# Early clearing of the spare DRAM rows, and a re-split of the scan-coefficient work between VectorE and GpSimd

A Trainium2 kernel in raw Bass, reviewed for correctness before it was run.

## The reference

~~~python
import numpy as np
import jax
import jax.numpy as jnp
def _softmax(x, axis=-1):
    return jax.nn.softmax(x, axis=axis)
def _gelu(x):
    return jax.nn.gelu(x, approximate=True)
def _silu(x):
    return jax.nn.silu(x)
def _sigmoid(x):
    return jax.nn.sigmoid(x)
def _layernorm(x, axis=-1, eps=1e-05):
    m = jnp.mean(x, axis=axis, keepdims=True)
    v = jnp.var(x, axis=axis, keepdims=True)
    return (x - m) / jnp.sqrt(v + eps)
def _scatter_add(tgt, idx, src, axis=0):
    return tgt.at[idx].add(src)
def _segment_sum(src, seg, n):
    return jax.ops.segment_sum(src, seg, n)
kernel_name = 'mk_vit_tower_cls_d1_tok_img1024_r4_d1f42b'
def setup_inputs(seed: int=0):
    np.random.seed(seed)
    _w = jnp.asarray
    def _rec_inputs():
        import jax
        import jax.numpy as jnp
        _rk = jax.random.key(seed)
        x = -0.00016672 + 0.999947 * jax.random.normal(jax.random.fold_in(_rk, 1), (64, 3, 96, 96), jnp.float32)
        cls_tok = 0.02 * jax.random.normal(jax.random.fold_in(_rk, 5), (1, 1, 256), jnp.float32)
        return (x, cls_tok)
    x, cls_tok = _rec_inputs()
    def _L0_tok_setup():
        import jax, jax.numpy as jnp
        import numpy as np
        PATCH = 16
        EPS = 1e-05
        def _patchify(x, p):
            B, C, H, W = x.shape
            hp, wp = (H // p, W // p)
            x = x.reshape(B, C, hp, p, wp, p)
            x = x.transpose(0, 2, 4, 1, 3, 5)
            return x.reshape(B, hp * wp, C * p * p)
        key = jax.random.key(seed)
        ks = jax.random.split(key, 6)
        B, C, H = (64, 3, 96)
        E = 256
        P = PATCH
        N = (H // P) ** 2
        D = C * P * P
        x = jax.random.normal(ks[0], (B, C, H, H), dtype=jnp.float32)
        W = jax.random.normal(ks[1], (D, E), dtype=jnp.float32) * (1.0 / np.sqrt(D))
        b = jnp.zeros((E,), dtype=jnp.float32)
        cls_token = jax.random.normal(ks[2], (1, 1, E), dtype=jnp.float32) * 0.02
        pos_embedding = jax.random.normal(ks[3], (1, N + 1, E), dtype=jnp.float32) * 0.02
        gamma = jnp.ones((E,), dtype=jnp.float32)
        beta = jnp.zeros((E,), dtype=jnp.float32)
        return {'x': x, 'W': W, 'b': b, 'cls_token': cls_token, 'pos_embedding': pos_embedding, 'gamma': gamma, 'beta': beta}
    _L0_tok_all = _L0_tok_setup()
    _L0_tok_in = {k: v for k, v in _L0_tok_all.items() if k in ('W', 'b', 'cls_token', 'pos_embedding', 'gamma', 'beta')}
    del _L0_tok_all
    def _L0_attn_setup():
        import jax, jax.numpy as jnp
        import numpy as np
        import math
        from jax import lax
        EPS = 1e-06
        def _layernorm(x, scale, bias):
            mu = jnp.mean(x, axis=-1, keepdims=True)
            var = jnp.var(x, axis=-1, keepdims=True)
            return (x - mu) * lax.rsqrt(var + EPS) * scale + bias
        def _rmsnorm(x, scale):
            ms = jnp.mean(x * x, axis=-1, keepdims=True)
            return x * lax.rsqrt(ms + EPS) * scale
        def _apply_rope(x, phi):
            half = x.shape[-1] // 2
            x_r, x_i = (x[..., :half], x[..., half:])
            c, s = (jnp.cos(phi), jnp.sin(phi))
            return jnp.concatenate([x_r * c - x_i * s, x_r * s + x_i * c], axis=-1)
        def _ssd_trapezoidal_scan(x_heads, B_ssm, C_ssm, dt, A, lam):
            a = jnp.exp(A[None, None, :] * dt)
            Bb, L, H, P = x_heads.shape
            N = B_ssm.shape[-1]
            xs = (jnp.moveaxis(x_heads, 1, 0), jnp.moveaxis(B_ssm, 1, 0), jnp.moveaxis(C_ssm, 1, 0), jnp.moveaxis(a, 1, 0), jnp.moveaxis(dt, 1, 0), jnp.moveaxis(lam, 1, 0))
            h0 = jnp.zeros((Bb, H, P, N), x_heads.dtype)
            def step(carry, inp):
                h, prev_Bx = carry
                x_t, B_t, C_t, a_t, dt_t, lam_t = inp
                Bx = jnp.einsum('bhp,bn->bhpn', x_t, B_t)
                ae = a_t[:, :, None, None]
                dte = dt_t[:, :, None, None]
                le = lam_t[:, :, None, None]
                h = ae * h + dte * (le * Bx + (1.0 - le) * ae * prev_Bx)
                y = jnp.einsum('bhpn,bn->bhp', h, C_t)
                return ((h, Bx), y)
            _, ys = lax.scan(step, (h0, jnp.zeros_like(h0)), xs)
            return jnp.moveaxis(ys, 0, 1)
        D_MODEL, D_STATE, N_HEADS, EXPAND = (256, 64, 16, 2)
        D_INNER = D_MODEL * EXPAND
        HEAD_DIM = D_INNER // N_HEADS
        PROJ = D_INNER + D_INNER + D_STATE + D_STATE + N_HEADS + N_HEADS
        key = jax.random.key(seed)
        ks = jax.random.split(key, 6)
        u = jax.random.normal(ks[0], (4, 1024, D_MODEL), dtype=jnp.float32)
        in_proj_w = jax.random.normal(ks[1], (D_MODEL, PROJ), dtype=jnp.float32) * D_MODEL ** (-0.5)
        A_log = jnp.log(jnp.arange(1, N_HEADS + 1, dtype=jnp.float32))
        uu = jax.random.uniform(ks[2], (N_HEADS,), dtype=jnp.float32, minval=math.log(0.001), maxval=math.log(0.1))
        dt_vals = jnp.clip(jnp.exp(uu), 0.0001)
        dt_bias = dt_vals + jnp.log(-jnp.expm1(-dt_vals))
        theta_w = jax.random.normal(ks[3], (D_MODEL, D_STATE // 2), dtype=jnp.float32) * 0.01
        out_proj_w = jax.random.normal(ks[4], (D_INNER, D_MODEL), dtype=jnp.float32) * D_INNER ** (-0.5)
        return {'u': u, 'norm_scale': jnp.ones((D_MODEL,), jnp.float32), 'norm_bias': jnp.zeros((D_MODEL,), jnp.float32), 'in_proj_w': in_proj_w, 'A_log': A_log, 'dt_bias': dt_bias, 'bcB_scale': jnp.ones((D_STATE,), jnp.float32), 'bcC_scale': jnp.ones((D_STATE,), jnp.float32), 'B_bias': jnp.zeros((D_STATE,), jnp.float32), 'C_bias': jnp.zeros((D_STATE,), jnp.float32), 'theta_w': theta_w, 'D': jnp.ones((N_HEADS,), jnp.float32), 'out_proj_w': out_proj_w}
    _L0_attn_all = _L0_attn_setup()
    _L0_attn_in = {k: v for k, v in _L0_attn_all.items() if k in ('norm_scale', 'norm_bias', 'in_proj_w', 'A_log', 'dt_bias', 'bcB_scale', 'bcC_scale', 'B_bias', 'C_bias', 'theta_w', 'D', 'out_proj_w')}
    del _L0_attn_all
    def _L0_ffn_setup():
        import jax, jax.numpy as jnp
        import numpy as np
        TOP_K = 2
        key = jax.random.key(seed)
        k1, k2, k3, k4 = jax.random.split(key, 4)
        B, S, H, I, E = (2, 512, 256, 1024, 8)
        return {'hidden_states': jax.random.normal(k1, (B, S, H), jnp.float32), 'gate_w': jax.random.normal(k2, (E, H), jnp.float32) * 0.02, 'gate_up_proj': jax.random.normal(k3, (E, 2 * I, H), jnp.float32) * 0.02, 'down_proj': jax.random.normal(k4, (E, H, I), jnp.float32) * 0.02}
    _L0_ffn_all = _L0_ffn_setup()
    _L0_ffn_in = {k: v for k, v in _L0_ffn_all.items() if k in ('gate_w', 'gate_up_proj', 'down_proj')}
    del _L0_ffn_all
    return {'x': x, 'cls_tok': cls_tok, 'L0_tok_W': _L0_tok_in['W'], 'L0_tok_b': _L0_tok_in['b'], 'L0_tok_cls_token': _L0_tok_in['cls_token'], 'L0_tok_pos_embedding': _L0_tok_in['pos_embedding'], 'L0_tok_gamma': _L0_tok_in['gamma'], 'L0_tok_beta': _L0_tok_in['beta'], 'L0_attn_norm_scale': _L0_attn_in['norm_scale'], 'L0_attn_norm_bias': _L0_attn_in['norm_bias'], 'L0_attn_in_proj_w': _L0_attn_in['in_proj_w'], 'L0_attn_A_log': _L0_attn_in['A_log'], 'L0_attn_dt_bias': _L0_attn_in['dt_bias'], 'L0_attn_bcB_scale': _L0_attn_in['bcB_scale'], 'L0_attn_bcC_scale': _L0_attn_in['bcC_scale'], 'L0_attn_B_bias': _L0_attn_in['B_bias'], 'L0_attn_C_bias': _L0_attn_in['C_bias'], 'L0_attn_theta_w': _L0_attn_in['theta_w'], 'L0_attn_D': _L0_attn_in['D'], 'L0_attn_out_proj_w': _L0_attn_in['out_proj_w'], 'L0_ffn_gate_w': _L0_ffn_in['gate_w'], 'L0_ffn_gate_up_proj': _L0_ffn_in['gate_up_proj'], 'L0_ffn_down_proj': _L0_ffn_in['down_proj']}
def reference(x, cls_tok, L0_tok_W, L0_tok_b, L0_tok_cls_token, L0_tok_pos_embedding, L0_tok_gamma, L0_tok_beta, L0_attn_norm_scale, L0_attn_norm_bias, L0_attn_in_proj_w, L0_attn_A_log, L0_attn_dt_bias, L0_attn_bcB_scale, L0_attn_bcC_scale, L0_attn_B_bias, L0_attn_C_bias, L0_attn_theta_w, L0_attn_D, L0_attn_out_proj_w, L0_ffn_gate_w, L0_ffn_gate_up_proj, L0_ffn_down_proj):
    import jax
    import jax.numpy as jnp
    def _L0_tok_ref(x, W, b, cls_token, pos_embedding, gamma, beta):
        import jax, jax.numpy as jnp
        import numpy as np
        PATCH = 16
        EPS = 1e-05
        def _patchify(x, p):
            B, C, H, W = x.shape
            hp, wp = (H // p, W // p)
            x = x.reshape(B, C, hp, p, wp, p)
            x = x.transpose(0, 2, 4, 1, 3, 5)
            return x.reshape(B, hp * wp, C * p * p)
        B = x.shape[0]
        patches = _patchify(x, PATCH)
        tok = jnp.einsum('bnd,de->bne', patches, W) + b
        cls = jnp.broadcast_to(cls_token, (B, 1, tok.shape[-1]))
        h = jnp.concatenate([cls, tok], axis=1) + pos_embedding
        mu = jnp.mean(h, axis=-1, keepdims=True)
        var = jnp.mean(jnp.square(h - mu), axis=-1, keepdims=True)
        out = (h - mu) * jax.lax.rsqrt(var + EPS) * gamma + beta
        return out
    def _L0_attn_ref(u, norm_scale, norm_bias, in_proj_w, A_log, dt_bias, bcB_scale, bcC_scale, B_bias, C_bias, theta_w, D, out_proj_w):
        import jax, jax.numpy as jnp
        import numpy as np
        import math
        from jax import lax
        EPS = 1e-06
        def _layernorm(x, scale, bias):
            mu = jnp.mean(x, axis=-1, keepdims=True)
            var = jnp.var(x, axis=-1, keepdims=True)
            return (x - mu) * lax.rsqrt(var + EPS) * scale + bias
        def _rmsnorm(x, scale):
            ms = jnp.mean(x * x, axis=-1, keepdims=True)
            return x * lax.rsqrt(ms + EPS) * scale
        def _apply_rope(x, phi):
            half = x.shape[-1] // 2
            x_r, x_i = (x[..., :half], x[..., half:])
            c, s = (jnp.cos(phi), jnp.sin(phi))
            return jnp.concatenate([x_r * c - x_i * s, x_r * s + x_i * c], axis=-1)
        def _ssd_trapezoidal_scan(x_heads, B_ssm, C_ssm, dt, A, lam):
            a = jnp.exp(A[None, None, :] * dt)
            Bb, L, H, P = x_heads.shape
            N = B_ssm.shape[-1]
            xs = (jnp.moveaxis(x_heads, 1, 0), jnp.moveaxis(B_ssm, 1, 0), jnp.moveaxis(C_ssm, 1, 0), jnp.moveaxis(a, 1, 0), jnp.moveaxis(dt, 1, 0), jnp.moveaxis(lam, 1, 0))
            h0 = jnp.zeros((Bb, H, P, N), x_heads.dtype)
            def step(carry, inp):
                h, prev_Bx = carry
                x_t, B_t, C_t, a_t, dt_t, lam_t = inp
                Bx = jnp.einsum('bhp,bn->bhpn', x_t, B_t)
                ae = a_t[:, :, None, None]
                dte = dt_t[:, :, None, None]
                le = lam_t[:, :, None, None]
                h = ae * h + dte * (le * Bx + (1.0 - le) * ae * prev_Bx)
                y = jnp.einsum('bhpn,bn->bhp', h, C_t)
                return ((h, Bx), y)
            _, ys = lax.scan(step, (h0, jnp.zeros_like(h0)), xs)
            return jnp.moveaxis(ys, 0, 1)
        D_MODEL, D_STATE, N_HEADS, EXPAND = (256, 64, 16, 2)
        D_INNER = D_MODEL * EXPAND
        HEAD_DIM = D_INNER // N_HEADS
        PROJ = D_INNER + D_INNER + D_STATE + D_STATE + N_HEADS + N_HEADS
        residual = u
        x_in = _layernorm(u, norm_scale, norm_bias)
        proj = x_in @ in_proj_w
        i = 0
        x = proj[..., i:i + D_INNER]
        i += D_INNER
        z = proj[..., i:i + D_INNER]
        i += D_INNER
        B_raw = proj[..., i:i + D_STATE]
        i += D_STATE
        C_raw = proj[..., i:i + D_STATE]
        i += D_STATE
        dt_raw = proj[..., i:i + N_HEADS]
        i += N_HEADS
        lam_raw = proj[..., i:i + N_HEADS]
        A = -jnp.exp(A_log)
        dt = jax.nn.softplus(dt_raw + dt_bias)
        lam = jax.nn.sigmoid(lam_raw)
        B_ssm = _rmsnorm(B_raw, bcB_scale) + B_bias
        C_ssm = _rmsnorm(C_raw, bcC_scale) + C_bias
        theta = u @ theta_w
        dt_scalar = jnp.mean(dt, axis=-1, keepdims=True)
        phi = jnp.cumsum(dt_scalar.astype(jnp.float32) * theta.astype(jnp.float32), axis=1).astype(B_ssm.dtype)
        B_ssm = _apply_rope(B_ssm, phi)
        C_ssm = _apply_rope(C_ssm, phi)
        x = jax.nn.silu(x)
        x_heads = x.reshape(*x.shape[:-1], N_HEADS, HEAD_DIM)
        y_heads = _ssd_trapezoidal_scan(x_heads, B_ssm, C_ssm, dt, A, lam)
        y_heads = y_heads + x_heads * D[None, None, :, None]
        y = y_heads.reshape(*y_heads.shape[:-2], D_INNER) * jax.nn.silu(z)
        y = y @ out_proj_w
        return y + residual
    def _L0_ffn_ref(hidden_states, gate_w, gate_up_proj, down_proj):
        import jax, jax.numpy as jnp
        import numpy as np
        TOP_K = 2
        B, S, H = hidden_states.shape
        E = gate_w.shape[0]
        x = hidden_states.reshape(-1, H)
        T = x.shape[0]
        probs = jax.nn.softmax(x @ gate_w.T, axis=-1)
        w, idx = jax.lax.top_k(probs, TOP_K)
        w = w / jnp.sum(w, axis=-1, keepdims=True)
        combine = jnp.zeros((T, E), x.dtype).at[jnp.arange(T)[:, None], idx].add(w)
        def step(acc, inputs):
            gup, dn, ce = inputs
            g, u = jnp.split(x @ gup.T, 2, axis=-1)
            acc = acc + ce[:, None] * (jax.nn.silu(g) * u @ dn.T)
            return (acc, None)
        out, _ = jax.lax.scan(step, jnp.zeros_like(x), (gate_up_proj, down_proj, combine.T))
        return out.reshape(B, S, H)
    h = _L0_tok_ref(x, L0_tok_W, L0_tok_b, L0_tok_cls_token, L0_tok_pos_embedding, L0_tok_gamma, L0_tok_beta)
    h = jnp.concatenate([jnp.broadcast_to(cls_tok, (h.shape[0], 1, h.shape[2])), h], axis=1)
    h = h + _L0_attn_ref(_layernorm(h, axis=-1), L0_attn_norm_scale, L0_attn_norm_bias, L0_attn_in_proj_w, L0_attn_A_log, L0_attn_dt_bias, L0_attn_bcB_scale, L0_attn_bcC_scale, L0_attn_B_bias, L0_attn_C_bias, L0_attn_theta_w, L0_attn_D, L0_attn_out_proj_w)
    h = h + _L0_ffn_ref(_layernorm(h, axis=-1), L0_ffn_gate_w, L0_ffn_gate_up_proj, L0_ffn_down_proj)
    return h
_drawn_inputs = setup_inputs
def setup_inputs(seed=0):
    import zlib
    import numpy as np
    out = dict(_drawn_inputs(seed))
    spreads = {'L0_tok_b': (0.0, 0.1),
     'L0_tok_gamma': (1.0, 0.2),
     'L0_tok_beta': (0.0, 0.1),
     'L0_attn_norm_scale': (1.0, 0.2),
     'L0_attn_norm_bias': (0.0, 0.1),
     'L0_attn_bcB_scale': (1.0, 0.2),
     'L0_attn_bcC_scale': (1.0, 0.2),
     'L0_attn_B_bias': (0.0, 0.33),
     'L0_attn_C_bias': (0.0, 0.438),
     'L0_attn_D': (1.0, 0.2)}
    factors = {'L0_attn_theta_w': 8.0,
     'L0_ffn_gate_w': 5.792,
     'L0_ffn_gate_up_proj': 4.936,
     'L0_ffn_down_proj': 4.953}
    for name, (base, spread) in spreads.items():
        noise = np.random.default_rng([zlib.crc32(name.encode()), seed]).standard_normal(out[name].shape)
        drawn = base * np.exp(spread * noise) if base else spread * noise
        out[name] = jnp.asarray(drawn.astype(out[name].dtype))
    for name, factor in factors.items():
        out[name] = (out[name] * factor).astype(out[name].dtype)
    return out
~~~

## The kernel before

This version passed the check below.

Parts that the change does not touch are left out, as marked.

~~~python
import concourse.bass as bass
from concourse import mybir
from concourse.alu_op_type import AluOpType as ALU
from contextlib import ExitStack
import numpy as np
BATCH, CH, IMG, PATCH = 64, 3, 96, 16
E = 256
HP = IMG // PATCH
NP = HP * HP
D = CH * PATCH * PATCH
L = NP + 2
G3 = 3
R = G3 * L
NT = -(-BATCH // G3)
LAST = (BATCH - G3 * (NT - 1)) * L
TOK = BATCH * L
INNER, STATE, HEADS = 512, 64, 16
HD = INNER // HEADS
HALF = STATE // 2
SMALL = 2 * STATE + 2 * HEADS + HALF
PROJ = 2 * INNER + 2 * STATE + 2 * HEADS
DC, KC, YC = D // 128, E // 128, INNER // 128
NE, FF = 8, 1024
FC = FF // 128
HFF = FF // 2
ST = TOK * 2 // 128 + NE - 1
STP = ST + ST % 2
RECW = E + NE
CW = E
ACC = TOK + 128
WEXP = KC * 2 * FF + FC * E
TURNS = 12
EARLY = 1
SLOTS = 3
PIECES = 2 * NT
PIECE = -(-NE * WEXP // PIECES)
OFF_GU, OFF_DN = 0, KC * 2 * FF
PRODUCTS = [(0, 0), (0, 1), (1, 0)]
f32, i32, f32r = mybir.dt.float32, mybir.dt.int32, mybir.dt.float32r
ACT = mybir.ActivationFunctionType
AX = mybir.AxisListType
TWO_PI = 2.0 * np.pi
MAGIC = 1.5 * 2.0 ** 23
PI_HI = float(np.float32(6.28125))
PI_MD = float(np.float32(TWO_PI - 6.28125))
PI_LO = float(TWO_PI - 6.28125 - np.float32(TWO_PI - 6.28125))
PI_IN = 3.1415925
CONST = {}
def constants():
# ... lines 50 to 52 left out
    parts = [
# ... lines 54 to 63 left out
        ("raw", (k % L == 0)[:, None]),
        ("valid", (np.arange(NT)[None, :] * R + k[:, None] < TOK)),
        ("far", (np.arange(NT)[None, :] * R + k[:, None] >= TOK) * -1000.0),
        ("rowid1", np.arange(NT)[None, :] * R + k[:, None] + 1),
        ("spare1", (TOK + k + 1)[:, None]),
        ("lanes", np.broadcast_to(k[None, :], (128, 128))),
        ("carry", np.broadcast_to((np.arange(NT) != 0)[None, None, :], (128, NE, NT)).reshape(128, -1)),
        ("carry8", np.broadcast_to((np.arange(NE) != 0)[None, :], (128, NE))),
        ("by128", np.broadcast_to(np.array([-1] + [128 * i for i in range(1, TOK // 128)])[None, :], (128, TOK // 128))),
        ("tiles", np.broadcast_to(np.arange(STP)[None, :], (128, STP))),
        ("experts", np.broadcast_to(np.arange(NE)[None, :], (128, NE))),
# ... lines 75 to 84 left out
CONSTS = constants()
def program(nc, patches, base_a, base_b, gammas, betas, w_tok, w_in, w_theta, norm_cols, head_rows,
            bc_rows, w_out, w_gate, w_experts, consts, out):
    rec = nc.dram_tensor("records", (ACC, RECW), f32, kind="Internal").ap()
    acc = nc.dram_tensor("accumulator", (ACC, E), f32, kind="Internal").ap()
    parts = [nc.dram_tensor("weights_" + n, (128, PIECES * PIECE), f32, kind="Internal").ap() for n in ("high", "low")]
    with ExitStack() as top:
        def sb(ctx, name, shape, dt=f32):
            return ctx.enter_context(nc.sbuf_tensor(name, shape, dt))
        def sems(names):
            return {n: top.enter_context(nc.semaphore(n)) for n in names.split()}
        ps = top.enter_context(nc.psum_tensor("ps", [128, 8, 512], f32))
# ... lines 97 to 105 left out
        with ExitStack() as mid:
            keep = dict(
                xz=sb(mid, "xz", [128, NT, 2 * INNER]),
                rot=sb(mid, "rot", [128, NT, 2, STATE]), loga=sb(mid, "loga", [128, NT, HEADS]),
                coef=sb(mid, "coef", [128, NT, HEADS]), diag=sb(mid, "diag", [128, NT, HEADS]))
            cut = dict(sems("whole_in0 whole_in1 high_ok low_ok high_out0 high_out1 low_out0 low_out1"),
                       whole=sb(mid, "whole_piece", [128, 2, PIECE]), high=sb(mid, "high_piece", [128, 2, PIECE], f32r))
            with ExitStack() as first:
                small = sb(first, "small", [128, NT, SMALL])
                hr = sb(first, "hr", [128, 3, HEADS])
                with ExitStack() as ctx:
                    embed_and_project(nc, ctx, sb, sems, ps, cst, c, keep, small, cut, parts, w_experts, rec, acc, patches,
                                      base_a, base_b, gammas, betas, w_tok, w_in, w_theta, norm_cols, bc_rows, consts,
                                      hr, head_rows)
                with ExitStack() as ctx:
                    scan_coefficients(nc, ctx, sb, sems, ps, c, keep, small, hr)
            with ExitStack() as ctx:
                mix_tokens(nc, ctx, sb, sems, ps, c, keep, cut, parts, w_experts, rec, logits, acc, w_out, w_gate)
        with ExitStack() as ctx:
            wts = sb(ctx, "wts", [128, SLOTS, 2 * WEXP], f32r)
            wload = sems("wdma0 wdma1 w_ready")
            with ExitStack() as inner:
                route(nc, inner, sb, sems, ps, c, logits, slot_row, tab, upto_e, onehot, rec, wts, wload, parts)
            experts(nc, ctx, sb, sems, ps, c, slot_row, tab, upto_e, onehot, rec, acc, wts, wload, parts, out)
def lag(eng, sem, i, n):
    if not isinstance(i, int) or i >= n:
# ... lines 132 to 169 left out
def embed_and_project(nc, ctx, sb, sems, ps, cst, c, keep, small, cut, parts, w_experts, rec, acc, patches,
# ... lines 171 to 174 left out
    wi = sb(ctx, "wi", [128, KC, PROJ])
    wth = sb(ctx, "wth", [128, KC, HALF])
    base = sb(ctx, "base", [128, E])
    gam = sb(ctx, "gam", [128, E])
    bet = sb(ctx, "bet", [128, E])
    ncol = sb(ctx, "ncol", [128, 2, KC])
    bcr = sb(ctx, "bcr", [128, 4, STATE])
    pre = sb(ctx, "pre", [128, E])
    hid = sb(ctx, "hid", [128, 2, E])
    hu = sb(ctx, "hu", [128, 2, E])
    ux = sb(ctx, "ux", [128, 2, 2, E])
    xt = sb(ctx, "xt", [128, 2, 4, R])
    bcw = sb(ctx, "bcw", [128, 2, STATE])
    junk = sb(ctx, "junk", [128, 2, STATE])
    st = sb(ctx, "st", [128, 6])
    mv1 = sb(ctx, "mv1", [128, 2, 2])
    mv2 = sb(ctx, "mv2", [128, 2, 2])
    rs1 = sb(ctx, "rs1", [128, 2])
    rs2 = sb(ctx, "rs2", [128, 2, 2])
    rcp = sb(ctx, "rcp", [128, 1])
    ms = sb(ctx, "ms", [128, 2])
    empty = sb(ctx, "empty", [128, RECW])
    s = sems("passed_a rowload wload tokload base_ok patch0 patch1 embedded pre_ok st1 mv1_ok var1_ok mean1_ok rs1_ok m1 n1 n2 "
             "hid_ok st2 mv2_ok var2_ok rcp_ok var3_ok rs2_ok u_ok ux_ok xt_ps xt_ok proj_ok silu_ok small_ok bcw_ok "
             "ms_ok rms_ok bn0 bn_ok hu_ok hu_out0 hu_out1 empty0 empty_out")
    patch, hu_out = [s["patch0"], s["patch1"]], [s["hu_out0"], s["hu_out1"]]
    tok = [ps[0:R, b, 0:E] for b in range(2)]
    tps = [ps[:, 2 + b, 0:4 * R].rearrange("p (a r) -> p a r", a=4) for b in range(2)]
    XP, ZP, SP_ = ps[0:R, 4, :], ps[0:R, 5, :], ps[0:R, 6, 0:SMALL]
    with nc.Block() as block:
        @block.sync
        def _(sp):
            sp.dma_start(pin[:, 0, :], patches[0]).then_inc(patch[0], 16)
            sp.dma_start(wt[:], w_tok).then_inc(s["tokload"], 16)
            sp.dma_start(pin[:, 1, :], patches[1]).then_inc(patch[1], 16)
            for dst, src in ((base[0:R, :], base_a), (pre[0:R, :], base_b), (cst[:], consts), (gam[0:R, :], gammas),
                             (bet[0:R, :], betas), (ncol[:], norm_cols)):
                sp.dma_start(dst, src).then_inc(s["rowload"], 16)
            for dst, src in ((wi[:], w_in), (wth[:], w_theta), (bcr[0:R], bc_rows), (hr[0:R], head_rows)):
                sp.dma_start(dst, src).then_inc(s["wload"], 16)
            def store_hu(i, b):
                sp.wait_ge(s["hu_ok"], i + 1)
                rows = LAST if isinstance(i, int) and i == NT - 1 else R
                sp.dma_start(acc[bass.ds(i * R, rows), :], hu[0:rows, b, :]).then_inc(hu_out[b], 16)
            def step(n, b):
                if live(n + 1):
                    load_piece(sp, cut, w_experts, n + 1, 1 - b)
                if live(n + 4) and not (isinstance(n, int) and n + 4 < 2):
                    sp.wait_ge(s["embedded"], n + 3)
                    sp.dma_start(pin[:, b, :], patches[bass.ds(n + 4, 1)].rearrange("o p n -> p (o n)")).then_inc(patch[b], 16)
                if live(n):
                    store_hu(n, b)
                if live(n):
                    store_piece(sp, cut, parts, n, b)
            steps(sp, step, 4, 0)
            sp.wait_ge(s["empty0"], 1)
            sp.dma_start(rec[TOK:ACC, :], empty[:]).then_inc(s["empty_out"], 16)
            sp.dma_start(acc[TOK:ACC, :], empty[:, 0:E]).then_inc(s["empty_out"], 16)
            sp.wait_ge(s["empty_out"], 32)
            for o in hu_out:
                sp.wait_ge(o, 16 * (NT // 2))
        @block.tensor
        def _(pe):
            ident = c("ident", 128)[0:R, 0:R]
            def embed(i, b):
                pe.wait_ge(patch[b], 8 * (i + 2 - b))
                lag(pe, s["pre_ok"], i, 2)
                for k in range(DC):
                    last = nc.tensor.matmul(tok[b], pin[:, b, k * R:(k + 1) * R], wt[:, k, :],
                                            start=(k == 0), stop=(k == DC - 1))
                last.then_inc(s["embedded"], 1)
            def turn(i, b):
                if isinstance(i, int) and i == 0:
                    pe.wait_ge(s["rowload"], 16 * 6)
                pe.wait_ge(s["ux_ok"], i + 1)
                lag(pe, s["xt_ok"], i, 2)
                for a in range(4):
                    last = nc.tensor.transpose(tps[b][:, a, :], ux[0:R, b, a // 2, (a % 2) * 128:(a % 2) * 128 + 128], ident)
                last.then_inc(s["xt_ps"], 1)
            def step(n, b):
                if live(n + 2):
                    embed(n + 2, b)
                if live(n + 1):
                    turn(n + 1, 1 - b)
                if live(n):
                    pe.wait_ge(s["xt_ok"], n + 1)
                    lag(pe, s["silu_ok"], n, 1)
                    lag(pe, s["small_ok"], n, 1)
                    if isinstance(n, int) and n == 0:
                        pe.wait_ge(s["wload"], 16 * 4)
                    for k in range(KC):
                        x = xt[:, b, 2 + k, :]
                        first, end = k == 0, k == KC - 1
                        nc.tensor.matmul(XP, x, wi[:, k, 0:INNER], start=first, stop=end)
                        nc.tensor.matmul(ZP, x, wi[:, k, INNER:2 * INNER], start=first, stop=end)
                        nc.tensor.matmul(SP_[:, 0:SMALL - HALF], x, wi[:, k, 2 * INNER:], start=first, stop=end)
                    for k in range(KC):
                        last = nc.tensor.matmul(SP_[:, SMALL - HALF:], xt[:, b, k, :], wth[:, k, :], start=(k == 0),
                                                stop=(k == KC - 1))
                    last.then_inc(s["proj_ok"], 1)
# ... lines 275 to 277 left out
        def _(dve):
            v = nc.vector
            v.memset(empty[:], 0.0).then_inc(s["empty0"], 1)
            dve.wait_ge(s["rowload"], 16 * 6)
            v.tensor_tensor(base[0:R, :], base[0:R, :], pre[0:R, :], ALU.add).then_inc(s["base_ok"], 1)
# ... lines 283 to 331 left out
            def take_bc(i, b):
                dve.wait_ge(s["proj_ok"], i + 1)
                lag(dve, s["bn_ok"], i, 1)
                v.tensor_copy(bcw[0:R].rearrange("p a n -> p (a n)"), SP_[:, 0:2 * STATE]).then_inc(s["bcw_ok"], 1)
            def take_rest(i, b):
                v.tensor_copy(row(small, i)[:, 2 * STATE:], SP_[:, 2 * STATE:]).then_inc(s["small_ok"], 1)
            def mean_square(i, b, a):
                if a == 0:
                    dve.wait_ge(s["bcw_ok"], i + 1)
                last = v.tensor_tensor_reduce(out=junk[0:R, a, :], in0=bcw[0:R, a, :], in1=bcw[0:R, a, :], scale=1.0 / STATE,
                                              scalar=1e-6, op0=ALU.mult, op1=ALU.add, accum_out=ms[0:R, a:a + 1])
                if a == 1:
# ... lines 344 to 352 left out
            def shift_bc(i, b):
                dve.wait_ge(s["bn0"], i + 1)
                v.tensor_tensor(row(small, i)[:, 0:2 * STATE], bcw[0:R].rearrange("p a n -> p (a n)"),
                                bcr[0:R, 2:4, :].rearrange("p a n -> p (a n)"), ALU.add).then_inc(s["bn_ok"], 1)
            def step(n, b):
# ... lines 358 to 386 left out
        @block.gpsimd
        def _(pool):
            g = nc.gpsimd
            half = c("neghalf")
            pool.wait_ge(s["rowload"], 16 * 6)
            def step(n, b):
                i, r1, r2 = n + 2, rs1[0:R, b:b + 1], rs2[0:R, b, :]
                if live(n - 1):
                    pool.wait_ge(s["ms_ok"], n)
                    g.tensor_tensor(ms[0:R, :], ms[0:R, :], half.to_broadcast([R, 2]), ALU.pow).then_inc(s["rms_ok"], 1)
                if live(i):
                    pool.wait_ge(s["var1_ok"], i + 1)
                    g.tensor_tensor(r1, r1, half, ALU.pow).then_inc(s["rs1_ok"], 1)
                if live(i):
                    pool.wait_ge(s["var3_ok"], i + 1)
                    g.tensor_tensor(r2, r2, half.to_broadcast([R, 2]), ALU.pow).then_inc(s["rs2_ok"], 1)
                if live(n + 1):
                    i, q = n + 1, 1 - b
                    pool.wait_ge(s["ux_ok"], i + 1)
                    if not isinstance(i, int) or i >= 2:
                        pool.wait_ge(hu_out[q], 8 * (i - q))
                    g.tensor_tensor(hu[0:R, q, :], hid[0:R, q, :], ux[0:R, q, 0, :], ALU.add).then_inc(s["hu_ok"], 1)
            steps(pool, step, 2, 1)
        @block.scalar
        def _(act):
            a = nc.scalar
            def step(n, b):
                if live(n + 1):
                    i, q = n + 1, 1 - b
                    act.wait_ge(s["xt_ps"], i + 1)
                    lag(act, s["proj_ok"], i, 2)
                    a.activation(xt[:, q, 0:2, :], tps[q][:, 0:2, :], ACT.Copy)
                    for k in range(KC):
                        last = a.activation(xt[:, q, 2 + k, :], tps[q][:, 2 + k, :], ACT.Identity, scale=ncol[:, 0, k:k + 1],
                                            bias=ncol[:, 1, k:k + 1])
                    last.then_inc(s["xt_ok"], 1)
                if live(n):
                    act.wait_ge(s["proj_ok"], n + 1)
                    a.activation(row(keep["xz"], n)[:, 0:INNER], XP, ACT.Silu)
                    a.activation(row(keep["xz"], n)[:, INNER:], ZP, ACT.Silu).then_inc(s["silu_ok"], 1)
                if live(n + 1):
                    high_of_piece(nc, act, cut, n + 1, 1 - b)
            act.wait_ge(s["rowload"], 16 * 6)
            steps(act, step, 1, 0)
def scan_coefficients(nc, ctx, sb, sems, ps, c, keep, small, hr):
    NH = NT * HEADS
    NA = NT * 2 * HALF
    ea = sb(ctx, "ea", [128, HEADS])
    dtv = sb(ctx, "dtv", [128, NT, HEADS])
    ab = sb(ctx, "ab", [128, NT, HEADS])
    el = sb(ctx, "el", [128, NT, HEADS])
    cn = sb(ctx, "cn", [128, NT, HEADS])
    cx = sb(ctx, "cx", [128, NT, HEADS])
    dm = sb(ctx, "dm", [128, NT])
    th = sb(ctx, "th", [128, NT, HALF])
    ang = sb(ctx, "ang", [128, NT, HALF])
    far = sb(ctx, "far", [128, NT, HALF])
    trig = sb(ctx, "trig", [128, 2, NT, HALF])
    kf = sb(ctx, "kf", [128, 2, NT, HALF])
    ra = sb(ctx, "ra", [128, NT, HALF])
    rb = sb(ctx, "rb", [128, NT, HALF])
    rc = sb(ctx, "rc", [128, NT, HALF])
    rd = sb(ctx, "rd", [128, NT, HALF])
    bc = sb(ctx, "bc", [128, NT, STATE])
    gtt = sb(ctx, "gtt", [128, NT])
    s = sems("dchain abs_in abs_ok soft_ok sig_ok ea_ok cx_ok theta_ok phi_ok shift_ok ang_ok far_ok sin_ok pchain")
    phi = [ps[0:R, q, 0:NT // 2 * HALF].rearrange("p (t n) -> p t n", n=HALF) for q in range(2)]
    PHI = ps[0:R, 0:2, 0:NT // 2 * HALF]
    sh = ps[0:R, 2, 0:NH].rearrange("p (t n) -> p t n", n=HEADS)
    HT = NT // 2
    def r(t):
        return t[0:R]
    def over_tiles(ap, n):
        return ap.rearrange("p (o n) -> p o n", o=1).to_broadcast([R, NT, n])
    with nc.Block() as block:
        @block.scalar
        def _(act):
            a = nc.scalar
            a.activation(r(ea), hr[0:R, 0, :], ACT.Exp).then_inc(s["ea_ok"], 1)
            a.activation(r(el), small[0:R, :, 2 * STATE + HEADS:2 * STATE + 2 * HEADS], ACT.Exp, scale=-1.0).then_inc(s["sig_ok"], 1)
            act.wait_ge(s["abs_in"], 1)
            a.activation(r(ab), r(dtv), ACT.Abs).then_inc(s["abs_ok"], 1)
            act.wait_ge(s["abs_ok"], 1)
            a.activation(r(ab), r(ab), ACT.Exp, scale=-1.0).then_inc(s["abs_ok"], 1)
            act.wait_ge(s["abs_ok"], 2)
            a.activation(r(ab), r(ab), ACT.Ln, bias=1.0).then_inc(s["soft_ok"], 1)
            act.wait_ge(s["ang_ok"], 1)
            a.activation(r(trig)[:, 1], r(ang), ACT.Sin)
            a.activation(r(far), r(ang), ACT.Abs).then_inc(s["far_ok"], 1)
            act.wait_ge(s["far_ok"], 1)
            a.activation(r(trig)[:, 0], r(far), ACT.Sin, scale=-1.0, bias=c("halfpi")).then_inc(s["sin_ok"], 1)
        @block.tensor
        def _(pe):
            pe.wait_ge(s["theta_ok"], 1)
            for q in range(2):
                last = nc.tensor.matmul(phi[q], c("upto")[:, 0:R], th[0:R, q * HT:(q + 1) * HT, :], start=True, stop=True)
            last.then_inc(s["phi_ok"], 1)
            pe.wait_ge(s["cx_ok"], 1)
            nc.tensor.matmul(sh, c("shift")[:, 0:R], r(cx), start=True, stop=True).then_inc(s["shift_ok"], 1)
        @block.vector
        def _(dve):
            v = nc.vector
            n = [0]
            def link(ins):
                n[0] += 1
                ins.then_inc(s["dchain"], 1)
                dve.wait_ge(s["dchain"], n[0])
            v.tensor_tensor(r(dtv), small[0:R, :, 2 * STATE:2 * STATE + HEADS], over_tiles(hr[0:R, 1, :], HEADS), ALU.add).then_inc(s["abs_in"], 1)
            dve.wait_ge(s["sig_ok"], 1)
            link(v.tensor_scalar_add(r(el), r(el), 1.0))
            link(v.reciprocal(r(el), r(el)))
            v.tensor_tensor(r(bc), small[0:R, :, 0:STATE], small[0:R, :, STATE:2 * STATE], ALU.mult)
            dve.wait_ge(s["soft_ok"], 1)
            link(v.scalar_tensor_tensor(out=r(dtv), in0=r(dtv), scalar=0.0, in1=r(ab), op0=ALU.max, op1=ALU.add))
            link(v.reduce_sum(r(dm), r(dtv), AX.X))
            link(v.tensor_scalar(r(dm), r(dm), 1.0 / HEADS, None, ALU.mult))
            v.tensor_tensor(r(th), small[0:R, :, SMALL - HALF:SMALL], dm[0:R, :, None].to_broadcast([R, NT, HALF]), ALU.mult).then_inc(s["theta_ok"], 1)
            link(v.tensor_tensor(r(cn), r(dtv), r(el), ALU.mult))
            link(v.tensor_scalar(r(el), r(el), -1.0, 1.0, ALU.mult, ALU.add))
            v.tensor_tensor(r(cx), r(dtv), r(el), ALU.mult).then_inc(s["cx_ok"], 1)
            dve.wait_ge(s["ea_ok"], 1)
            link(v.tensor_tensor(r(keep["loga"]), r(dtv), over_tiles(r(ea), HEADS), ALU.mult))
            link(v.tensor_scalar(r(keep["loga"]), r(keep["loga"]), -1.0, None, ALU.mult))
            dve.wait_ge(s["phi_ok"], 1)
            turns = kf[0:R, 0].rearrange("p t n -> p (t n)")
            halves = turns.rearrange("p (q m) -> p q m", q=2)
            flat = ang[0:R].rearrange("p t n -> p (t n)")
            link(v.tensor_scalar(halves, PHI, 1.0 / TWO_PI, MAGIC, ALU.mult, ALU.add))
            link(v.tensor_scalar(turns, turns, MAGIC, None, ALU.subtract))
            link(v.scalar_tensor_tensor(out=flat.rearrange("p (q m) -> p q m", q=2), in0=halves, scalar=-PI_HI, in1=PHI,
                                        op0=ALU.mult, op1=ALU.add))
            for part in (PI_MD, PI_LO):
                link(v.scalar_tensor_tensor(out=flat, in0=turns, scalar=-part, in1=flat, op0=ALU.mult, op1=ALU.add))
            v.tensor_scalar(r(ang), r(ang), PI_IN, -PI_IN, ALU.min, ALU.max).then_inc(s["ang_ok"], 1)
            dve.wait_ge(s["shift_ok"], 1)
            link(v.tensor_tensor(r(keep["coef"]), r(cn), sh, ALU.add))
            link(v.reduce_sum(r(gtt), r(bc), AX.X))
            link(v.tensor_tensor(r(keep["diag"]), r(cn), gtt[0:R, :, None].to_broadcast([R, NT, HEADS]), ALU.mult))
            link(v.tensor_tensor(r(keep["diag"]), r(keep["diag"]), over_tiles(hr[0:R, 2, :], HEADS), ALU.add))
            dve.wait_ge(s["sin_ok"], 1)
            re, im = small[0:R, :, 0:HALF], small[0:R, :, HALF:STATE]
            co, si = trig[0:R, 0], trig[0:R, 1]
            v.tensor_tensor(r(ra), re, co, ALU.mult)
            v.tensor_tensor(r(rb), im, si, ALU.mult)
            v.tensor_tensor(r(kf)[:, 0], re, si, ALU.mult)
            link(v.tensor_tensor(r(kf)[:, 1], im, co, ALU.mult))
            v.tensor_tensor(keep["rot"][0:R, :, 0, 0:HALF], r(ra), r(rb), ALU.subtract)
            link(v.tensor_tensor(keep["rot"][0:R, :, 0, HALF:STATE], r(kf)[:, 0], r(kf)[:, 1], ALU.add))
            re, im = small[0:R, :, STATE:STATE + HALF], small[0:R, :, STATE + HALF:2 * STATE]
            v.tensor_tensor(r(ra), re, si, ALU.mult)
            link(v.tensor_tensor(r(rb), im, co, ALU.mult))
            v.tensor_tensor(keep["rot"][0:R, :, 1, HALF:STATE], r(ra), r(rb), ALU.add)
        @block.gpsimd
        def _(pool):
            g = nc.gpsimd
            pool.wait_ge(s["sin_ok"], 1)
            re, im = small[0:R, :, STATE:STATE + HALF], small[0:R, :, STATE + HALF:2 * STATE]
            co, si = trig[0:R, 0], trig[0:R, 1]
            g.tensor_tensor(r(rc), re, co, ALU.mult)
            g.tensor_tensor(r(rd), im, si, ALU.mult).then_inc(s["pchain"], 1)
            pool.wait_ge(s["pchain"], 1)
            g.tensor_tensor(keep["rot"][0:R, :, 1, 0:HALF], r(rc), r(rd), ALU.subtract)
def mix_tokens(nc, ctx, sb, sems, ps, c, keep, cut, parts, w_experts, rec, logits, acc, w_out, w_gate):
    wo = sb(ctx, "wo", [128, YC, E])
    wg = sb(ctx, "wg", [128, KC, NE])
    rotb = sb(ctx, "rotb", [128, 2, 2, STATE])
    bct = sb(ctx, "bct", [STATE, 2, 2, R])
    gm = sb(ctx, "gm", [128, 2, R])
    la = sb(ctx, "la", [128, HEADS, L])
    dec = sb(ctx, "dec", [128, 2, HEADS, L])
    wm = sb(ctx, "wm", [128, 2, HEADS * R])
    xc = sb(ctx, "xc", [128, 2, INNER])
    xq = sb(ctx, "xq", [128, 2, INNER])
    yg = sb(ctx, "yg", [128, 2, INNER])
    yt = sb(ctx, "yt", [128, YC, R])
    hu = sb(ctx, "hu3", [128, 2, E])
    h1 = sb(ctx, "h1", [128, 2, E])
    xn = sb(ctx, "xn", [128, 2, E])
    xnt = sb(ctx, "xnt", [128, KC, R])
    st = sb(ctx, "st3", [128, 6])
    mv = sb(ctx, "mv3", [128, 2])
    rs = sb(ctx, "rs3", [128, 1])
    s = sems("passed_b w2load rot_ok bct_ps bct_ok g_ok gm_ok la_ok d_ok dec_ok wm_ok xc_ok xq_ok y_ok y1_ok yg_ok yt_ps yt_ok o_ok "
             "h1_ok st3_ok mv3_ok var4_ok rs3_ok xn_ok xnt_ps xnt_ok l_ok lg_ok h1_out0 h1_out1 xn_out0 xn_out1 hu_in0 hu_in1")
    YP = ps[0:R, 0, :]
    DP = ps[0:R, 1:3, 0:HEADS * L // 2]
    BP = ps[0:STATE, 3, 0:2 * R].rearrange("p (a r) -> p a r", a=2)
    GP, LP = ps[0:R, 4, 0:R], ps[0:R, 4, 128:128 + NE]
    TP = ps[:, 5, 0:YC * R].rearrange("p (a r) -> p a r", a=YC)
    OP = ps[0:R, 6, 0:E]
    XP = ps[:, 7, 0:KC * R].rearrange("p (a r) -> p a r", a=KC)
    h1_out, xn_out = [s["h1_out0"], s["h1_out1"]], [s["xn_out0"], s["xn_out1"]]
    hu_in = [s["hu_in0"], s["hu_in1"]]
    AHEAD, BEHIND = 3, 3
    with nc.Block() as block:
        @block.sync
        def _(sp):
            sp.dma_start(wo[:], w_out).then_inc(s["w2load"], 16)
            sp.dma_start(wg[:], w_gate).then_inc(s["w2load"], 16)
            def load_hu(i, b):
                lag(sp, s["h1_ok"], i, 2)
                rows = LAST if isinstance(i, int) and i == NT - 1 else R
                sp.dma_start(hu[0:rows, b, :], acc[bass.ds(i * R, rows), :]).then_inc(hu_in[b], 16)
            def store(i, b):
                rows = LAST if isinstance(i, int) and i == NT - 1 else R
                sp.wait_ge(s["h1_ok"], i + 1)
                sp.dma_start(acc[bass.ds(i * R, rows), :], h1[0:rows, b, :]).then_inc(h1_out[b], 16)
                sp.wait_ge(s["xn_ok"], i + 1)
                sp.dma_start(rec[bass.ds(i * R, rows), 0:E], xn[0:rows, b, :]).then_inc(xn_out[b], 16)
            def step(n, b):
                if live(n + 1):
# ... lines 598 to 710 left out
        def _(dve):
# ... lines 712 to 723 left out
            def gated(i, b):
# ... lines 725 to 728 left out
                dve.wait_ge(s["y1_ok"], i + 1)
                v.tensor_tensor(yg[0:R, b, :], yg[0:R, b, :], row(keep["xz"], i)[:, INNER:], ALU.mult).then_inc(s["yg_ok"], 1)
            def low_part(i, b):
                low_of_piece(v, dve, cut, NT + i, b)
# ... lines 733 to 761 left out
        @block.gpsimd
        def _(pool):
            g = nc.gpsimd
            def heads(ap):
                return ap.rearrange("p (h d) -> p h d", h=HEADS)
            def step(n, b):
                if live(n + 3):
                    i, q = n + 3, 1 - b
                    lag(pool, s["bct_ps"], i, 2)
                    g.tensor_copy(rotb[0:R, q].rearrange("p a n -> p (a n)"),
                                  row(keep["rot"][:].rearrange("p t a n -> p t (a n)"), i)).then_inc(s["rot_ok"], 1)
                    lag(pool, s["d_ok"], i, 1)
                    g.tensor_tensor(la[0:R], row(keep["loga"], i)[:, :, None].to_broadcast([R, HEADS, L]),
                                    c("step")[:, None, :].to_broadcast([R, HEADS, L]), ALU.mult).then_inc(s["la_ok"], 1)
                if live(n + 1):
                    i, q = n + 1, 1 - b
                    lag(pool, s["y_ok"], i, 2)
                    g.tensor_tensor(heads(xc[0:R, q, :]), heads(row(keep["xz"], i)[:, 0:INNER]),
                                    row(keep["coef"], i)[:, :, None].to_broadcast([R, HEADS, HD]), ALU.mult).then_inc(s["xc_ok"], 1)
                    lag(pool, s["y1_ok"], i, 2)
                    g.tensor_tensor(heads(xq[0:R, q, :]), heads(row(keep["xz"], i)[:, 0:INNER]),
                                    row(keep["diag"], i)[:, :, None].to_broadcast([R, HEADS, HD]), ALU.mult).then_inc(s["xq_ok"], 1)
                if live(n - 2):
                    pool.wait_ge(s["var4_ok"], n - 1)
                    g.tensor_tensor(rs[0:R, :], rs[0:R, :], c("neghalf"), ALU.pow).then_inc(s["rs3_ok"], 1)
            steps(pool, step, AHEAD, BEHIND)
def load_expert(sp, wts, wload, parts, e):
    for turn in range(TURNS):
# ... lines 790 to 798 left out
def route(nc, ctx, sb, sems, ps, c, logits, slot_row, tab, upto_e, onehot, rec, wts, wload, parts):
# ... lines 800 to 807 left out
    run_ = sb(ctx, "run_", [128, NE, NT])
    cmp_ = sb(ctx, "cmp_", [128, NE, TOK // 128])
    te = sb(ctx, "te", [128, NE])
    ti = sb(ctx, "ti", [128, NE])
# ... lines 812 to 815 left out
    A, B = NT * 2 * 128, NT * 2 * (128 + STP)
# ... lines 817 to 821 left out
    ef = sb(ctx, "ef", [128, 2, ST])
    s = sems("ls_ok ex_ok comb_ok sel_ok cnt_ok rchain place_ok slot_ok comb_out")
    WP = ps[0:R, 0, 0:NT * NE].rearrange("p (t e) -> p t e", e=NE)
    TPS = ps[:, 1, 0:NT * NE].rearrange("p (t e) -> p e t", e=NE)
    SLOT = ps[:, 2, 0:ST]
    SLOTP = ps[:, 2, 0:STP]
    PARTS = 2
    TH = NT // PARTS
    def r(t):
        return t[0:R]
    with nc.Block() as block:
        @block.sync
        def _(sp):
            for e in range(EARLY):
                load_expert(sp, wts, wload, parts, e)
                if e == 0:
                    sp.wait_ge(s["comb_ok"], 1)
                    sp.dma_start(rec[0:(NT - 1) * R, CW:RECW].rearrange("(t p) w -> p t w", p=R),
                                 comb[0:R, 0:NT - 1, :]).then_inc(s["comb_out"], 16)
                    sp.dma_start(rec[(NT - 1) * R:TOK, CW:RECW], comb[0:LAST, NT - 1, :]).then_inc(s["comb_out"], 16)
            sp.wait_ge(s["comb_out"], 32)
        @block.scalar
# ... lines 844 to 860 left out
        def _(dve):
# ... lines 862 to 891 left out
            link(v.tensor_tensor_scan(run_[:].rearrange("p e t -> p (e t)"), c("carry", 128), tot[:].rearrange("p e t -> p (e t)"),
                                      0.0, ALU.mult, ALU.add))
            link(v.tensor_tensor(cmp_[:], run_[:, :, NT - 1:NT].to_broadcast([128, NE, TOK // 128]),
                                 c("by128", 128)[:, None, :].to_broadcast([128, NE, TOK // 128]), ALU.is_gt))
            link(v.reduce_sum(te[:], cmp_[:], AX.X))
            link(v.tensor_tensor_scan(ti[:], c("ones", 128)[:, 0:NE], te[:], 0.0, ALU.mult, ALU.add))
# ... lines 898 to 937 left out
def experts(nc, ctx, sb, sems, ps, c, slot_row, tab, upto_e, onehot, rec, acc, wts, wload, parts, out):
# ... lines 939 to 947 left out
    give = sb(ctx, "give", [128, 2], i32)
    s = sems("passed_c take_ok rec0 rec1 xt4_ps xhigh_ok xt4_ok gu_ok sg_ok hh_ok ht_ps hhigh_ok ht_ok dn_ok wj_ok ws_ok ys_ok add0 add1 copied")
    recd, added = [s["rec0"], s["rec1"]], [s["add0"], s["add1"]]
    GUP = [[ps[:, 2 * q, :], ps[:, 2 * q + 1, :]] for q in range(2)]
    HT = [ps[:, 4 + q, :].rearrange("p (a r) -> p a r", a=4) for q in range(2)]
    YP = ps[:, 6, 0:E]
    XP = ps[:, 7, 0:KC * 128].rearrange("p (a r) -> p a r", a=KC)
# ... lines 955 to 964 left out
    with nc.Block() as block:
        @block.sync
        def _(sp):
# ... lines 968 to 972 left out
            for q in range(2):
                sp.wait_ge(added[q], 16 * ((ST + 1 - q) // 2))
            sp.dma_start(out.rearrange("b l e -> (b l) e"), acc[0:TOK, :]).then_inc(s["copied"], 16)
            sp.wait_ge(s["copied"], 16)
        @block.gpsimd
        def _(pool):
            def record(t, b):
                pool.wait_ge(s["take_ok"], t + 1)
                settle(pool, s["passed_c"])
                nc.gpsimd.indirect_dma_start(
                    out=xr[:, b, :], out_offset=None, in_=rec,
                    in_offset=bass.IndirectOffsetOnAxis(ap=take[:, b:b + 1], axis=0)).then_inc(recd[b], 16)
            def step(i, b, before, more):
                if not isinstance(i, int) or i < ST - 2:
                    pool.wait_ge(s["ws_ok"], i + 1)
                    pool.wait_ge(s["xt4_ps"], i + 1)
                    record(i + 2, b)
                if before:
                    scatter(i - 1, 1 - b)
            def scatter(t, b):
                pool.wait_ge(s["ys_ok"], t + 1)
                if not isinstance(t, int) or t >= 1:
                    pool.wait_ge(added[1 - b], 8 * t if b == 0 else 8 * (t + 1))
                settle(pool, s["passed_c"])
                nc.gpsimd.indirect_dma_start(
                    out=acc, out_offset=bass.IndirectOffsetOnAxis(ap=give[:, b:b + 1], axis=0),
                    in_=ys[:, b, :], in_offset=None, compute_op=ALU.add).then_inc(added[b], 16)
            record(0, 0)
            record(1, 1)
            each_tile(pool, step)
            scatter(ST - 1, 0)
        @block.tensor
# ... lines 1005 to 1146 left out
def kernel(x, cls_tok, L0_tok_W, L0_tok_b, L0_tok_cls_token, L0_tok_pos_embedding, L0_tok_gamma, L0_tok_beta,
# ... lines 1148 to 1159 left out
    base_a = np.tile(np.concatenate([np.zeros_like(pos[:1]), pos], 0), (G3, 1))
    base_b = np.tile(np.concatenate([f(cls_tok)[0], f(L0_tok_cls_token)[0], np.broadcast_to(f(L0_tok_b), (NP, E))], 0), (G3, 1))
    gam = np.tile(np.concatenate([np.ones_like(pos[:1]), np.broadcast_to(f(L0_tok_gamma), (L - 1, E))], 0), (G3, 1))
    bet = np.tile(np.concatenate([np.zeros_like(pos[:1]), np.broadcast_to(f(L0_tok_beta), (L - 1, E))], 0), (G3, 1))
# ... lines 1164 to 1181 left out
    for name, a in arrays.items():
        fed["in_" + name] = np.ascontiguousarray(a)
        args[name] = nc.dram_tensor("in_" + name, a.shape, mybir.dt.from_np(a.dtype), kind="ExternalInput").ap()
    out = nc.dram_tensor("result", (BATCH, L, E), f32, kind="ExternalOutput").ap()
# ... lines 1186 to 1188 left out
~~~

## The change

The two stores that zero the spare rows of `rec` and `acc` move ahead of the tile loop, so that they finish in its shadow. In `scan_coefficients`, the product `bc` and the log decay `loga` move from VectorE to GpSimd. The negation of `ea` is done once on the small row, `1 - lam` gets its own tile `rest`, and the 1/HEADS factor is folded into the product that makes `th`. The aim is a shorter dependent VectorE chain before the two matmuls.

~~~diff
--- before.py
+++ after.py
@@ -211,8 +211,11 @@
                              (bet[0:R, :], betas), (ncol[:], norm_cols)):
                 sp.dma_start(dst, src).then_inc(s["rowload"], 16)
             for dst, src in ((wi[:], w_in), (wth[:], w_theta), (bcr[0:R], bc_rows), (hr[0:R], head_rows)):
                 sp.dma_start(dst, src).then_inc(s["wload"], 16)
+            sp.wait_ge(s["empty0"], 1)
+            sp.dma_start(rec[TOK:ACC, :], empty[:]).then_inc(s["empty_out"], 16)
+            sp.dma_start(acc[TOK:ACC, :], empty[:, 0:E]).then_inc(s["empty_out"], 16)
             def store_hu(i, b):
                 sp.wait_ge(s["hu_ok"], i + 1)
                 rows = LAST if isinstance(i, int) and i == NT - 1 else R
                 sp.dma_start(acc[bass.ds(i * R, rows), :], hu[0:rows, b, :]).then_inc(hu_out[b], 16)
@@ -226,11 +229,8 @@
                     store_hu(n, b)
                 if live(n):
                     store_piece(sp, cut, parts, n, b)
             steps(sp, step, 4, 0)
-            sp.wait_ge(s["empty0"], 1)
-            sp.dma_start(rec[TOK:ACC, :], empty[:]).then_inc(s["empty_out"], 16)
-            sp.dma_start(acc[TOK:ACC, :], empty[:, 0:E]).then_inc(s["empty_out"], 16)
             sp.wait_ge(s["empty_out"], 32)
             for o in hu_out:
                 sp.wait_ge(o, 16 * (NT // 2))
         @block.tensor
@@ -448,9 +448,10 @@
     rc = sb(ctx, "rc", [128, NT, HALF])
     rd = sb(ctx, "rd", [128, NT, HALF])
     bc = sb(ctx, "bc", [128, NT, STATE])
     gtt = sb(ctx, "gtt", [128, NT])
-    s = sems("dchain abs_in abs_ok soft_ok sig_ok ea_ok cx_ok theta_ok phi_ok shift_ok ang_ok far_ok sin_ok pchain")
+    rest = sb(ctx, "rest", [128, NT, HEADS])
+    s = sems("bc_ok dt_ok nea_ok dchain abs_in abs_ok soft_ok sig_ok ea_ok cx_ok theta_ok phi_ok shift_ok ang_ok far_ok sin_ok pchain")
     phi = [ps[0:R, q, 0:NT // 2 * HALF].rearrange("p (t n) -> p t n", n=HALF) for q in range(2)]
     PHI = ps[0:R, 0:2, 0:NT // 2 * HALF]
     sh = ps[0:R, 2, 0:NH].rearrange("p (t n) -> p t n", n=HEADS)
     HT = NT // 2
@@ -491,23 +492,22 @@
                 n[0] += 1
                 ins.then_inc(s["dchain"], 1)
                 dve.wait_ge(s["dchain"], n[0])
             v.tensor_tensor(r(dtv), small[0:R, :, 2 * STATE:2 * STATE + HEADS], over_tiles(hr[0:R, 1, :], HEADS), ALU.add).then_inc(s["abs_in"], 1)
+            dve.wait_ge(s["ea_ok"], 1)
+            v.tensor_scalar(r(ea), r(ea), -1.0, None, ALU.mult).then_inc(s["nea_ok"], 1)
             dve.wait_ge(s["sig_ok"], 1)
             link(v.tensor_scalar_add(r(el), r(el), 1.0))
             link(v.reciprocal(r(el), r(el)))
-            v.tensor_tensor(r(bc), small[0:R, :, 0:STATE], small[0:R, :, STATE:2 * STATE], ALU.mult)
+            link(v.tensor_scalar(r(rest), r(el), -1.0, 1.0, ALU.mult, ALU.add))
             dve.wait_ge(s["soft_ok"], 1)
-            link(v.scalar_tensor_tensor(out=r(dtv), in0=r(dtv), scalar=0.0, in1=r(ab), op0=ALU.max, op1=ALU.add))
+            v.scalar_tensor_tensor(out=r(dtv), in0=r(dtv), scalar=0.0, in1=r(ab), op0=ALU.max, op1=ALU.add).then_inc(s["dt_ok"], 1)
+            dve.wait_ge(s["dt_ok"], 1)
             link(v.reduce_sum(r(dm), r(dtv), AX.X))
-            link(v.tensor_scalar(r(dm), r(dm), 1.0 / HEADS, None, ALU.mult))
-            v.tensor_tensor(r(th), small[0:R, :, SMALL - HALF:SMALL], dm[0:R, :, None].to_broadcast([R, NT, HALF]), ALU.mult).then_inc(s["theta_ok"], 1)
+            v.scalar_tensor_tensor(out=r(th), in0=small[0:R, :, SMALL - HALF:SMALL], scalar=1.0 / HEADS,
+                                   in1=dm[0:R, :, None].to_broadcast([R, NT, HALF]), op0=ALU.mult, op1=ALU.mult).then_inc(s["theta_ok"], 1)
+            v.tensor_tensor(r(cx), r(dtv), r(rest), ALU.mult).then_inc(s["cx_ok"], 1)
             link(v.tensor_tensor(r(cn), r(dtv), r(el), ALU.mult))
-            link(v.tensor_scalar(r(el), r(el), -1.0, 1.0, ALU.mult, ALU.add))
-            v.tensor_tensor(r(cx), r(dtv), r(el), ALU.mult).then_inc(s["cx_ok"], 1)
-            dve.wait_ge(s["ea_ok"], 1)
-            link(v.tensor_tensor(r(keep["loga"]), r(dtv), over_tiles(r(ea), HEADS), ALU.mult))
-            link(v.tensor_scalar(r(keep["loga"]), r(keep["loga"]), -1.0, None, ALU.mult))
             dve.wait_ge(s["phi_ok"], 1)
             turns = kf[0:R, 0].rearrange("p t n -> p (t n)")
             halves = turns.rearrange("p (q m) -> p q m", q=2)
             flat = ang[0:R].rearrange("p t n -> p (t n)")
@@ -519,8 +519,9 @@
                 link(v.scalar_tensor_tensor(out=flat, in0=turns, scalar=-part, in1=flat, op0=ALU.mult, op1=ALU.add))
             v.tensor_scalar(r(ang), r(ang), PI_IN, -PI_IN, ALU.min, ALU.max).then_inc(s["ang_ok"], 1)
             dve.wait_ge(s["shift_ok"], 1)
             link(v.tensor_tensor(r(keep["coef"]), r(cn), sh, ALU.add))
+            dve.wait_ge(s["bc_ok"], 1)
             link(v.reduce_sum(r(gtt), r(bc), AX.X))
             link(v.tensor_tensor(r(keep["diag"]), r(cn), gtt[0:R, :, None].to_broadcast([R, NT, HEADS]), ALU.mult))
             link(v.tensor_tensor(r(keep["diag"]), r(keep["diag"]), over_tiles(hr[0:R, 2, :], HEADS), ALU.add))
             dve.wait_ge(s["sin_ok"], 1)
@@ -538,8 +539,12 @@
             v.tensor_tensor(keep["rot"][0:R, :, 1, HALF:STATE], r(ra), r(rb), ALU.add)
         @block.gpsimd
         def _(pool):
             g = nc.gpsimd
+            g.tensor_tensor(r(bc), small[0:R, :, 0:STATE], small[0:R, :, STATE:2 * STATE], ALU.mult).then_inc(s["bc_ok"], 1)
+            pool.wait_ge(s["nea_ok"], 1)
+            pool.wait_ge(s["dt_ok"], 1)
+            g.tensor_tensor(r(keep["loga"]), r(dtv), over_tiles(r(ea), HEADS), ALU.mult)
             pool.wait_ge(s["sin_ok"], 1)
             re, im = small[0:R, :, STATE:STATE + HALF], small[0:R, :, STATE + HALF:2 * STATE]
             co, si = trig[0:R, 0], trig[0:R, 1]
             g.tensor_tensor(r(rc), re, co, ALU.mult)
~~~

## The check

The check is the build for the chip, then a run in the instruction-level simulator with its race detector on. The run must end, and the outputs must be finite and agree with the reference within bounds. The ways it can end:

A. it passes
B. a data race: two accesses to the same memory (SBUF, PSUM or DRAM) that nothing orders, a PSUM bank conflict among them
C. a semaphore race: a wait that different increments can meet, or an increment or clear that is not ordered with a wait and can change what the wait sees
D. deadlock or hang: instructions wait on each other for ever, whether the build finds the cycle, the simulator stops, or the run times out
E. NaN or inf turns up in an output or on the way
F. wrong values: finite, but they differ from the reference by more than the check allows
G. a read of memory that was never written or still holds another tile's data, or an access out of bounds
H. the build refuses the kernel: no space, an operand or instruction that the hardware rules do not allow, or a check of the builder such as low-precision accumulation
I. the chip stops the program with an error

## The review, before the run

**`ea` (three engines).** ScalarE writes it (`ea_ok`). VectorE waits `ea_ok` and negates it in place (`nea_ok`). GpSimd waits `nea_ok` before reading it for `loga`. Nothing writes `ea` afterwards.

**`dtv`.** VectorE writes it first (`abs_in`), and ScalarE reads it for Abs. The in-place softplus sum waits `soft_ok`, which comes after both `abs_ok` steps, so Abs has finished reading. The sum increments `dt_ok`. VectorE waits for it before `reduce_sum`, and GpSimd waits for it before `loga`. No later write to `dtv` exists, so GpSimd may read it late.

**`el` and `rest`.** The add, the reciprocal and `rest = 1 - el` are all linked through `dchain`. The old code overwrote `el` after `cn`. Now `cx` reads `rest` and `cn` reads `el`, and neither operand is written again. That makes the new order of `cx` before `cn` harmless.

**`bc`.** GpSimd's first instruction reads `small`, which the previous block finished, and increments `bc_ok`. VectorE waits `bc_ok` before `reduce_sum(r(gtt), r(bc), AX.X)`.

**`loga` without an increment.** This place deserves the least trust. GpSimd writes `keep["loga"]` with no semaphore, and `mix_tokens` reads it in the next block. The closing `keep["rot"]` writes on VectorE and GpSimd also carry no increment. GpSimd reads them in that next block through `rotb`. The earlier version passed that way, so the block boundary already covers an un-signalled final write. `loga` is issued before the last `rot` write in the same queue.

**`th`.** `scalar_tensor_tensor` takes a strided [114, 22, 32] slice, the immediate 1/16 and a stride-0 view of `dm`, which is linked. Three-dimensional operands already appear in the passing calls. Scaling by 1/16 is exact short of underflow, so `th` does not change in substance.

**Deadlock.** ScalarE's first two instructions need no wait, so `ea_ok` and `sig_ok` always arrive. VectorE's first instruction gives `abs_in` before it waits `ea_ok`. GpSimd gives `bc_ok` before any wait. Of VectorE's work, GpSimd's waits need only what precedes VectorE's `bc_ok` wait. No cycle exists.

**Counts.** `nea_ok`, `dt_ok` and `bc_ok` each get one increment and are waited at 1. `link` counts `dchain` in Python and waits after every linked instruction, so removed and added links keep in step. The visible lists total roughly 134 semaphores, below the 256 on the core, of which some are reserved.

**PSUM.** `phi` uses banks 0 and 1 and `sh` uses bank 2. While VectorE reads PHI, TensorE can write only `sh`, in another bank. `coef` reads `sh` after `shift_ok`.

**Early clearing stores.** `sp.wait_ge(s["empty0"], 1)` depends only on VectorE's opening memset, which itself waits for nothing. `empty_out` receives 2 × 16 and is waited at 32 before the block ends, so `empty` is not released early.

The stores cover rows 2432 to 2559. The last tile starts at 21 × 114 = 2394 and writes LAST = 38 rows, ending at 2432, so it is disjoint from them. Full tiles end at or below 2394. Loop stores use run-time row offsets, but passing code already keeps a load and a store of different `acc` tiles in flight together. Disjoint run-time ranges are therefore accepted.

**Space.** `rest` adds 22 × 16 × 4 = 1408 bytes per partition. `keep`, `cut`, `small` and `hr` take about 140.6 KB (decimal) and the scan tiles now take about 45.3 KB, about 185.9 KB together. The Trainium skill's SBUF page gives about 208 KiB usable per partition, leaving some 27 KB for `cst` and the routing tables, part of which is not shown. The name `rest` could clash only with a tile in the omitted lines.

**Numerics.** Negating `ea` before the multiply is exact. `coef`, `diag` and the rotation are unchanged. No new tile is read before it is written.

Chances: A 93%, B 2%, C 1%, D 1%, E 0.3%, F 0.7%, G 0.5%, H 1.2%, I 0.3%.

Forecast: A

## The result

The version passed the check.

## Which parts matter

Each of these was run through the same check:

- the change without its part at lines 215 to 215 (from `def store_hu(i, b):`) of the kernel before: deadlocked ("DeadlockException: Deadlock detected! / simulate(): machine quiescent with 5 timeline(s) still parked — deadlock: /   core 0 I-1021: parked on SemWait { wait: SyncWait { sync_type: semaphore, id: 97, ant_name: Some("barrier_Pool_Activation_PE_DVE_SP_release"), wait_mode: sem_ge_imm, wait_value: Some(1), wait_reg: None }, receive_overhead_ns: 4 }")
- the change without its part at lines 230 to 232 (from `sp.wait_ge(s["empty0"], 1)`) of the kernel before: failed with a data race ("RaceCondition: Single-core race (core 0) / WRITE(bc) without proper synchronization with prior op READ(empty) that updates empty_out to 48, but this WRITE only waited on empty_out >= 32. The prior op is SDMA packets on HWDGE queue of SP (qSPDynamicHW) engines 0,1,2,3,4,5,6,7,8,9,10,11,12,13,14,15 (#123 on engine 0). / Prior Instruction I-198 :  SP DMACopy wait:S[empty0]>=1 out=[dt.float32@records_set+642048:[[264, 128], [1, 264]]] in=[dt.float32@empty_set:[[264, 128], [1, 264]]] queue=qSPDynamicHW mode=Copy oob_is_err=True cce_op=AluOpType.bypass single_")
- the change without its part at lines 498 to 509 (from `v.tensor_tensor(r(bc), small[0:R, :, 0:STATE], small[0:R, :, STATE:2 *`) of the kernel before: failed with a data race ("RaceCondition: Single-core race (core 0) / WRITE(bc) without proper synchronization with prior op WRITE(bc) which is Pool instruction #94, but this WRITE is only synchronized with Pool instructions through #93. / Prior Instruction I-1123 :  PL TensorTensor out=[dt.float32@bc_set:[[1408, 114], [1, 1408]]] in=[dt.float32@small_set:[[4224, 114], [192, 22], [1, 64]], dt.float32@small_set+64:[[4224, 114], [192, 22], [1, 64]]] op=AluOpType.mult  update:S[bc_ok]++1")

## Why

The pass rests on the orderings and counts below. Three runs with a part left out test two of them: the moved stores and the writer of `bc`.

**Moved stores.** `sp.wait_ge(s["empty0"], 1)` now stands before the loop. It needs only VectorE's opening memset, so SP reaches the loop. The two stores give `empty_out` 2 × 16 = 32, which is the value of `sp.wait_ge(s["empty_out"], 32)`. The move only works as a pair.

- Without the insertion no store remains. SP comes to its wait for 32 with no increment issued, while the other engines come to the end of the block. The run deadlocked. The printed entry is parked on `barrier_Pool_Activation_PE_DVE_SP_release`, which fits engines held at the block's end by SP. That SP is the holder follows from the code; the printed text does not name it.
- With both copies kept there are four stores: `rec` to 16, `acc` to 32, `rec` to 48, `acc` to 64. The wait for 32 can be met by the early pair. The detector reported a late store to `records` that "updates empty_out to 48" and whose read of `empty` nothing orders before the write of `bc`.

The second run also shows that `bc` overlaps the released bytes of `empty`. GpSimd's new first instruction waits for nothing inside its block, so its write has to be ordered after the stores' reads of `empty` in the earlier block, and SP's wait at the end of that block does this.

**One writer of `bc`.** VectorE's product had to go when GpSimd took it over. With old lines 498 to 509 restored, which also drops the increment of `dt_ok`, the detector found two unordered writes, GpSimd's and a second one synchronised with Pool only "through #93". In the full change, `dve.wait_ge(s["bc_ok"], 1)` orders the one write before `reduce_sum`.

**`dtv` and `ea`.** The final `dtv` write increments `dt_ok`, which both VectorE and GpSimd await. `ea` goes from ScalarE through `ea_ok` to the in-place negation, then through `nea_ok` to GpSimd. GpSimd also waits for `dt_ok`, which a later VectorE instruction increments, so whether `nea_ok` is needed besides is not shown by any run.

**`rest`.** `cx` now comes before `cn`. With `1 - lam` still written over `el`, `cn` would use the wrong factor (not run). The separate tile, linked through `dchain`, removes that dependence on order.

**`loga` without an increment.** It is read by GpSimd in the next block, as the un-signalled `rot` writes already were. The detector accepted this. The phrase "through #93" is consistent with a block boundary ordering earlier Pool work, but no run isolates the boundary.

**Disjoint rows.** The early stores cover rows 2432 to 2559. The last tile starts at 2394 and stores 38 rows, so it ends at 2432.

**Numerics.** Negating before the product is exact, and scaling by 1/16 is exact short of underflow. The comparison with the reference passed.

The evidence does not settle whether the change saves time, nor what each new wait would do if removed alone.

## On a chip

The pass shows no timing: the Trainium skill's GPSIMD page puts two-input elementwise work at about half VectorE's speed, and its SBUF page says a VectorE instruction with two SBUF inputs contends with a GpSimd instruction that reads SBUF, so moving `bc` and `loga` could cost time. How the block boundary completes the un-signalled `loga` write on a chip is not shown by anything printed here.

## The review in hindsight

The forecast was right. The runs test two of its steps.

The first was the count "`empty_out` receives 2 × 16 and is waited at 32 before the block ends, so `empty` is not released early". The two runs on that part confirm it from both sides: with no stores the kernel deadlocks, and with four the wait no longer covers the late pair.

The second was following `bc` to its single GpSimd writer and to VectorE's wait on `bc_ok`. The run with the old VectorE lines restored confirms that a second writer races.

One gap is real. The `bc` paragraph says "GpSimd's first instruction reads `small`, which the previous block finished", and treats only the read. The write is as exposed, since it has no wait inside its block and lands on bytes released from `empty`. The two contexts opened one after the other in `program` suggest such reuse, and the review did not join this to its own `empty_out` count.

It named the un-signalled `loga` as the least trusted place. No run with a part left out isolated that place; the margin shown to be thin was the reuse of `empty`'s bytes.

## What to carry to other kernels

When a store moves to another point, check that the old copy is gone and that the increments still equal the wait. Here too few gave a deadlock, and too many let the wait pass with the later stores' reads not ordered before the reuse of their source bytes.

When work moves to another engine's first slot in a phase, check what it overwrites as well as what it reads. Its output may lie on bytes that a DMA of the previous phase still reads, and a write left behind on the old engine races with it unless something orders the two.
